# Panel 0 of the adjacency turned on chip for both chunks, one shared load semaphore per group, and a new order of PSUM reads in the output stage

A Trainium2 kernel in raw Bass, reviewed for correctness before it was run.

## The reference

~~~python
import numpy as np
import jax
import jax.numpy as jnp
def _softmax(x, axis=-1):
    return jax.nn.softmax(x, axis=axis)
def _gelu(x):
    return jax.nn.gelu(x, approximate=True)
def _silu(x):
    return jax.nn.silu(x)
def _sigmoid(x):
    return jax.nn.sigmoid(x)
def _layernorm(x, axis=-1, eps=1e-05):
    m = jnp.mean(x, axis=axis, keepdims=True)
    v = jnp.var(x, axis=axis, keepdims=True)
    return (x - m) / jnp.sqrt(v + eps)
def _scatter_add(tgt, idx, src, axis=0):
    return tgt.at[idx].add(src)
def _segment_sum(src, seg, n):
    return jax.ops.segment_sum(src, seg, n)
kernel_name = 'mk_adj_preln_d1_adj_r2_351932'
def setup_inputs(seed: int=0):
    np.random.seed(seed)
    _w = jnp.asarray
    def _rec_inputs():
        import jax
        import jax.numpy as jnp
        _gk = jax.random.key(seed)
        x = 0.0001732 + 1 * jax.random.normal(jax.random.fold_in(_gk, 1), (5120, 64), jnp.float32)
        _w = (1.0 + jnp.arange(5120, dtype=jnp.float32)) ** (-0.5)
        _w = _w / _w.mean()
        _pij = jnp.clip(0.00078125 * _w[:, None] * _w[None, :], 0.0, 1.0)
        _a = jax.random.uniform(jax.random.fold_in(_gk, 2), (5120, 5120)) < _pij
        _af = _a.astype(jnp.float32)
        _af = _af * jax.random.uniform(jax.random.fold_in(_gk, 3), (5120, 5120), jnp.float32, 0.05, 0.02)
        adj = _af
        return (x, adj)
    x, adj = _rec_inputs()
    def _L0_gnn_setup():
        import jax, jax.numpy as jnp
        import numpy as np
        N_USERS = 2048
        N_ITEMS = 3072
        EMB = 64
        LN_EPS = 1e-05
        key = jax.random.key(seed)
        ks = jax.random.split(key, 10)
        N = N_USERS + N_ITEMS
        ego = jax.random.normal(ks[0], (N, EMB), jnp.float32)
        adj = (jax.random.uniform(ks[1], (N, N), jnp.float32) < 0.01).astype(jnp.float32) * 0.02
        xav = float(np.sqrt(6.0 / (EMB + EMB)))
        W_u = jax.random.uniform(ks[2], (EMB, EMB), jnp.float32, -xav, xav)
        W_i = jax.random.uniform(ks[3], (EMB, EMB), jnp.float32, -xav, xav)
        diag_u = jax.random.uniform(ks[4], (N_USERS,), jnp.float32, 0.99, 1.01)
        diag_i = jax.random.uniform(ks[5], (N_ITEMS,), jnp.float32, 0.99, 1.01)
        par_u = jax.random.uniform(ks[6], (2,), jnp.float32, 0.0, 0.99)
        par_i = jax.random.uniform(ks[7], (2,), jnp.float32, 0.0, 0.99)
        ln_gamma = jnp.ones((EMB,), jnp.float32)
        ln_beta = jnp.zeros((EMB,), jnp.float32)
        return {'ego_embeddings': ego, 'adj': adj, 'W_u': W_u, 'diag_u': diag_u, 'par_u': par_u, 'W_i': W_i, 'diag_i': diag_i, 'par_i': par_i, 'ln_gamma': ln_gamma, 'ln_beta': ln_beta}
    _L0_gnn_all = _L0_gnn_setup()
    _L0_gnn_in = {k: v for k, v in _L0_gnn_all.items() if k in ('W_u', 'diag_u', 'par_u', 'W_i', 'diag_i', 'par_i', 'ln_gamma', 'ln_beta')}
    del _L0_gnn_all
    return {'x': x, 'adj': adj, 'L0_gnn_W_u': _L0_gnn_in['W_u'], 'L0_gnn_diag_u': _L0_gnn_in['diag_u'], 'L0_gnn_par_u': _L0_gnn_in['par_u'], 'L0_gnn_W_i': _L0_gnn_in['W_i'], 'L0_gnn_diag_i': _L0_gnn_in['diag_i'], 'L0_gnn_par_i': _L0_gnn_in['par_i'], 'L0_gnn_ln_gamma': _L0_gnn_in['ln_gamma'], 'L0_gnn_ln_beta': _L0_gnn_in['ln_beta']}
def reference(x, adj, L0_gnn_W_u, L0_gnn_diag_u, L0_gnn_par_u, L0_gnn_W_i, L0_gnn_diag_i, L0_gnn_par_i, L0_gnn_ln_gamma, L0_gnn_ln_beta):
    import jax
    import jax.numpy as jnp
    def _L0_gnn_ref(ego_embeddings, adj, W_u, diag_u, par_u, W_i, diag_i, par_i, ln_gamma, ln_beta):
        import jax, jax.numpy as jnp
        import numpy as np
        N_USERS = 2048
        N_ITEMS = 3072
        EMB = 64
        LN_EPS = 1e-05
        nu = diag_u.shape[0]
        res = ego_embeddings
        ego_u = ego_embeddings[:nu]
        ego_i = ego_embeddings[nu:]
        u = par_u[0] * par_u[1] * (diag_u[:, None] * ego_u @ W_u) + ego_u
        i = par_i[0] * par_i[1] * (diag_i[:, None] * ego_i @ W_i) + ego_i
        e = jnp.concatenate([u, i], axis=0)
        h = adj @ (adj.T @ e)
        mu = jnp.mean(h, axis=-1, keepdims=True)
        var = jnp.var(h, axis=-1, keepdims=True)
        out = (h - mu) * jax.lax.rsqrt(var + LN_EPS) * ln_gamma + ln_beta + res
        return out
    h = jnp.maximum(_layernorm(x, axis=-1), 0.0)
    x = x + _L0_gnn_ref(h, adj, L0_gnn_W_u, L0_gnn_diag_u, L0_gnn_par_u, L0_gnn_W_i, L0_gnn_diag_i, L0_gnn_par_i, L0_gnn_ln_gamma, L0_gnn_ln_beta)
    return x
_drawn_inputs = setup_inputs
def setup_inputs(seed=0):
    import zlib
    import numpy as np
    out = dict(_drawn_inputs(seed))
    spreads = {'L0_gnn_ln_gamma': (1.0, 0.2), 'L0_gnn_ln_beta': (0.0, 0.1)}
    factors = {'L0_gnn_diag_u': 8.0, 'L0_gnn_W_i': 2.924, 'L0_gnn_diag_i': 8.0}
    for name, (base, spread) in spreads.items():
        noise = np.random.default_rng([zlib.crc32(name.encode()), seed]).standard_normal(out[name].shape)
        drawn = base * np.exp(spread * noise) if base else spread * noise
        out[name] = jnp.asarray(drawn.astype(out[name].dtype))
    for name, factor in factors.items():
        out[name] = (out[name] * factor).astype(out[name].dtype)
    return out
~~~

## The kernel before

This version failed with a data race:

~~~text
PsumBankConflict: PSUM bank conflict (core 0): DVE READ(turn) and the earlier Activation READ(turn) both use PSUM bank 6, partitions 0-31, and nothing orders them: the earlier instruction is Activation instruction #142 and engine DVE is only synchronized with Activation instructions through #141. Two engines may not access one 2048-byte PSUM bank within the same 32-partition quadrant at the same time, reads included and whether or not their bytes overlap (here partitions 0-127 on Activation and 0-127 on DVE): the bank is one single-ported RAM per partition and the hardware does not arbitrate. On trn2 the NEFF runs to completion and NRT reports TRAINIUM_NC_ERROR_TYPE_PSUM_COLLISION (NRT_EXEC_COMPLETED_WITH_ERR, code 1004), a colliding read can return corrupted data and a colliding Activation or DVE write is mostly dropped; measured for every pairing of a PE write, an Activation read or write and a DVE read or write in one block, clean across quadrants and across banks. Order the two with a semaphore wait, or put them on different banks. (neuron-cc's scheduler fences such pairs, in a pass concourse does not run; Tile serializes the accesses to each PSUM bank.)
Prior Instruction I-568 : ACT Activation wait:S[s_var]>=4 out=[dt.float32@squares_set+512:[[1024, 128], [1, 512]]] in=[dt.float32@turn_set:[[1024, 128], [1, 512]], 0, 1, 0] func=ActivationFunctionType.Square  update:S[s_squares]++1
[cut]
~~~

~~~python
from contextlib import ExitStack
import concourse.bass as bass
from concourse import mybir
P = 128
N = 5120
D = 64
N_USERS = 2048
CHUNK = 512
PANELS = N // CHUNK
BLOCKS = CHUNK // P
GROUPS = N // (2 * CHUNK)
GT = 2 * BLOCKS
TILES = N // P
USER_GROUPS = N_USERS // (2 * CHUNK)
TURNS = GROUPS * BLOCKS // 2
LAST = PANELS - 1
LAST_LOADED = (0, 1, 2, 3, 4)
LAST_TURNED = [m for m in range(GROUPS) if m not in LAST_LOADED]
LN_EPS = 1e-5
F32 = mybir.dt.float32
BF16 = mybir.dt.bfloat16
ALU = mybir.AluOpType
ACT = mybir.ActivationFunctionType
AX = mybir.AxisListType
def gnn_layer(nc, x, adj_rows, adj_cols, adj_last, w_u, w_i, diag, par_u, par_i, gamma, beta, out):
    ctx = ExitStack()
    with ctx:
        def sb(name, shape):
            return ctx.enter_context(nc.sbuf_tensor(name, shape, F32))
        def sem(name):
            return ctx.enter_context(nc.semaphore(name))
        turned = sb("turned", [P, 2, GROUPS, BLOCKS, CHUNK])
        direct = sb("direct", [P, GROUPS, BLOCKS, CHUNK])
        cols = sb("cols", [P, GROUPS, BLOCKS, CHUNK])
        xs = sb("xs", [P, TILES, D])
        e = sb("e", [P, TILES, D])
        ident = sb("ident", [P, P])
        centre = sb("centre", [P, P])
        wdiag = sb("wdiag", [P, 2, P])
        diag_s = sb("diag_s", [P, TILES])
        par = sb("par", [P, 2, 2])
        gamma_s = sb("gamma_s", [P, D])
        beta_s = sb("beta_s", [P, D])
        eps = sb("eps", [P, 1])
        centred = sb("centred", [P, 2, GT, D])
        squares = sb("squares", [P, 2, GT, D])
        scaled = sb("scaled", [P, 2, GT, D])
        mean = sb("mean", [P, 2, GT])
        var = sb("var", [P, 2, GT])
        rstd = sb("rstd", [P, 2, GT])
        across = sb("across", [P, 2, CHUNK])
        t_across = sb("t_across", [P, CHUNK])
        t = sb("t", [P, 2, BLOCKS, D])
        zeros = ctx.enter_context(nc.sbuf_tensor("zeros", [P, CHUNK], BF16))
        h_acc = ctx.enter_context(nc.psum_tensor("h_acc", [P, GROUPS, CHUNK], F32))
        t_acc = ctx.enter_context(nc.psum_tensor("t_acc", [P, CHUNK], F32))
        turn = ctx.enter_context(nc.psum_tensor("turn", [P, 2, CHUNK], F32))
        s_x = [sem(f"s_x{m}") for m in range(GROUPS)]
        s_diag = sem("s_diag")
        s_vectors = sem("s_vectors")
        s_w = sem("s_w")
        s_turned = [[sem(f"s_turned{a}{m}") for m in range(GROUPS)] for a in range(2)]
        s_direct = [sem(f"s_direct{m}") for m in range(GROUPS)]
        s_cols = [sem(f"s_cols{m}") for m in range(GROUPS)]
        s_eps = sem("s_eps")
        s_zero = sem("s_zero")
        s_ident = sem("s_ident")
        s_centre_part = sem("s_centre_part")
        s_centre = sem("s_centre")
        s_sum = sem("s_sum")
        s_mean = sem("s_mean")
        s_centred = sem("s_centred")
        s_squares = sem("s_squares")
        s_var = sem("s_var")
        s_std = sem("s_std")
        s_rstd = sem("s_rstd")
        s_scale = sem("s_scale")
        s_h = sem("s_h")
        s_dh = sem("s_dh")
        s_dh_across = sem("s_dh_across")
        s_dh_copied = sem("s_dh_copied")
        s_dhw = sem("s_dhw")
        s_dhw_copied = sem("s_dhw_copied")
        s_dhw_back = sem("s_dhw_back")
        s_e = sem("s_e")
        s_res_part = sem("s_res_part")
        s_res = sem("s_res")
        s_first_done = sem("s_first_done")
        s_group_done = sem("s_group_done")
        s_turn_full = [sem(f"s_turn_full{b}") for b in range(2)]
        s_turn_kept = [sem(f"s_turn_kept{b}") for b in range(2)]
        s_t_across = sem("s_t_across")
        s_t_back = sem("s_t_back")
        s_t = sem("s_t")
        s_o_across = sem("s_o_across")
        s_o_centred = sem("s_o_centred")
        s_o_gamma = sem("s_o_gamma")
        s_o_scaled = sem("s_o_scaled")
        s_o_done = sem("s_o_done")
        s_out = sem("s_out")
        def middle_steps(eng, step):
            with eng.Fori(0, PANELS // 2 - 1) as i:
                step(2 * i + 1, 1, i)
                step(2 * i + 2, 0, i + 1)
        def turned_groups(g):
            return LAST_TURNED if isinstance(g, int) and g == LAST else list(range(GROUPS))
        def turns_before(g, m):
            return TURNS * g + BLOCKS // 2 * turned_groups(g).index(m)
        def turned_loads(a, half):
            return half + 2 * a
        def rows_of(m):
            return slice(GT * m, GT * (m + 1))
        def by_tile(v, d=D):
            return v.unsqueeze(2).to_broadcast([P, GT, d])
        block = ctx.enter_context(nc.Block())
        @block.sync
        def _(sp):
            sp.dma_start(xs[:, 0:GT, :], x[:, 0:GT, :]).then_inc(s_x[0], 16)
            sp.dma_start(diag_s[:], diag).then_inc(s_diag, 16)
            for n, v in enumerate((par_u, par_i)):
                sp.dma_start(par[:, n, :], v.partition_broadcast(P)).then_inc(s_diag, 16)
            def load(where, what, signal):
                sp.dma_start(where.rearrange("p b c -> p (b c)"), what).then_inc(signal, 16)
            def load_cols(g, m):
                load(cols[:, m], adj_cols[g, m], s_cols[m])
            def step(g, a, half):
                for m in range(GROUPS):
                    sp.wait_ge(s_group_done, GROUPS * (g - 1) + m + 1)
                    load(turned[:, a, m], adj_rows[g, m, 0], s_turned[a][m])
                    load(direct[:, m], adj_rows[g, m, 1], s_direct[m])
                    load_cols(g - 1, m)
            for m in range(GROUPS):
                load(turned[:, 1, m], adj_rows[0, m, 0], s_turned[1][m])
                load(direct[:, m], adj_rows[0, m, 1], s_direct[m])
            middle_steps(sp, step)
            step(LAST, LAST % 2, LAST // 2)
            for m in range(GROUPS):
                sp.wait_ge(s_group_done, GROUPS * LAST + m + 1)
                if m in LAST_LOADED:
                    load(turned[:, 0, m], adj_last[LAST_LOADED.index(m)], s_turned[0][m])
                load_cols(LAST, m)
            for m in range(GROUPS):
                sp.wait_ge(s_o_done, m + 1)
                sp.dma_start(out[:, rows_of(m), :], xs[:, rows_of(m), :]).then_inc(s_out, 16)
            sp.wait_ge(s_out, 16 * GROUPS)
        @block.gpsimd
        def _(pool):
            nc.gpsimd.memset(eps[:], LN_EPS).then_inc(s_eps, 1)
            nc.gpsimd.memset(ident[:], 0.0).then_inc(s_zero, 1)
            nc.gpsimd.memset(wdiag[:], 0.0).then_inc(s_zero, 1)
            nc.gpsimd.memset(zeros[:], 0.0).then_inc(s_zero, 1)
            nc.gpsimd.memset(centre[:], 0.0).then_inc(s_zero, 1)
            pool.wait_ge(s_zero, 4)
            nc.gpsimd.affine_select(out=ident[:], in_=ident[:], compare_op=ALU.not_equal, fill=1.0, base=0,
                                    pattern=[[-1, P]], channel_multiplier=1).then_inc(s_ident, 1)
            for m in range(GROUPS):
                if m == 0:
                    pool.wait_ge(s_scale, 2)
                if m >= 2:
                    pool.wait_ge(s_dh_across, m - 1)
                pool.wait_ge(s_h, m + 1)
                nc.gpsimd.tensor_tensor(scaled[:, m % 2], e[:, rows_of(m), :], by_tile(diag_s[:, rows_of(m)]),
                                        ALU.mult).then_inc(s_dh, 1)
                nc.gpsimd.tensor_tensor(xs[:, rows_of(m), :], xs[:, rows_of(m), :], e[:, rows_of(m), :],
                                        ALU.add).then_inc(s_res_part, 1)
            pool.wait_ge(s_vectors, 32)
            for m in range(GROUPS):
                pool.wait_ge(s_res_part, m + 1)
                nc.gpsimd.tensor_tensor(xs[:, rows_of(m), :], xs[:, rows_of(m), :],
                                        beta_s[:].unsqueeze(1).to_broadcast([P, GT, D]),
                                        ALU.add).then_inc(s_res, 1)
            pool.wait_ge(s_res, GROUPS)
            for d in range(2):
                half = slice(D * d, D * (d + 1))
                nc.gpsimd.memset(centre[half, half], -1.0 / D).then_inc(s_centre_part, 1)
            pool.wait_ge(s_centre_part, 2)
            nc.gpsimd.affine_select(out=centre[:], in_=centre[:], compare_op=ALU.not_equal, fill=1.0 - 1.0 / D,
                                    base=0, pattern=[[-1, P]], channel_multiplier=1).then_inc(s_centre, 1)
        @block.scalar
        def _(act):
            for m in range(1, GROUPS):
                act.dma_start(xs[:, GT * m:GT * (m + 1), :], x[:, GT * m:GT * (m + 1), :]).then_inc(s_x[m], 16)
            act.wait_ge(s_zero, 4)
            for n, w in enumerate((w_u, w_i)):
                for d in range(2):
                    act.dma_start(wdiag[D * d:D * (d + 1), n, D * d:D * (d + 1)], w).then_inc(s_w, 16)
            act.dma_start(gamma_s[:], gamma.partition_broadcast(P)).then_inc(s_vectors, 16)
            act.dma_start(beta_s[:], beta.partition_broadcast(P)).then_inc(s_vectors, 16)
            def square(n):
                act.wait_ge(s_centred, n + 1)
                if n >= 2:
                    act.wait_ge(s_var, n - 1)
                nc.scalar.activation(squares[:, n % 2], centred[:, n % 2], ACT.Square).then_inc(s_squares, 1)
            def square_out(m):
                n = GROUPS + m
                act.wait_ge(s_o_centred, m + 1)
                act.wait_ge(s_var, n - 1)
                nc.scalar.activation(squares[:, n % 2], turn[:, m % 2].rearrange("p (k d) -> p k d", d=D),
                                     ACT.Square).then_inc(s_squares, 1)
            def std(n):
                act.wait_ge(s_var, n + 1)
                if n == 0:
                    act.wait_ge(s_eps, 1)
                nc.scalar.activation(var[:, n % 2], var[:, n % 2], ACT.Sqrt, bias=eps[:],
                                     scale=1.0 / D).then_inc(s_std, 1)
            def dh_across(m):
                act.wait_ge(s_dh_across, m + 1)
                if m >= 2:
                    act.wait_ge(s_dhw_back, m - 1)
                nc.scalar.copy(across[:, m % 2], h_acc[:, m]).then_inc(s_dh_copied, 1)
            def dhw_across(m):
                act.wait_ge(s_dhw, m + 1)
                nc.scalar.copy(across[:, m % 2], h_acc[:, m]).then_inc(s_dhw_copied, 1)
            def keep_turn(g, a, m, b):
                act.wait_ge(s_turn_full[b % 2], turns_before(g, m) + b // 2 + 1)
                nc.scalar.copy(turned[:, a, m, :, P * b:P * (b + 1)],
                               turn[:, b % 2].rearrange("p (k r) -> p k r", k=BLOCKS)
                               ).then_inc(s_turn_kept[b % 2], 1)
            def keep_t_across(g):
                act.wait_ge(s_first_done, g + 1)
                nc.scalar.copy(t_across[:], t_acc[:]).then_inc(s_t_across, 1)
            def step(g, a, half):
                for m in range(GROUPS):
                    if m == GROUPS - 1:
                        keep_t_across(g)
                    if m in turned_groups(g):
                        for b in range(1, BLOCKS, 2):
                            keep_turn(g, a, m, b)
            square(0)
            square(1)
            std(0)
            for b in range(2):
                keep_turn(0, 0, 0, b)
            dh_across(0)
            square(2)
            std(1)
            for b in range(2, BLOCKS):
                keep_turn(0, 0, 0, b)
            dhw_across(0)
            for b in range(BLOCKS):
                keep_turn(0, 0, 1, b)
            for m in range(GROUPS):
                if m + 3 < GROUPS:
                    square(m + 3)
                if m + 2 < GROUPS:
                    std(m + 2)
                if m + 1 < GROUPS:
                    dh_across(m + 1)
                if m + 2 < GROUPS:
                    for b in range(2):
                        keep_turn(0, 0, m + 2, b)
                if m + 1 < GROUPS:
                    dhw_across(m + 1)
                if m + 2 < GROUPS:
                    for b in range(2, BLOCKS):
                        keep_turn(0, 0, m + 2, b)
            keep_t_across(0)
            middle_steps(act, step)
            step(LAST, LAST % 2, LAST // 2)
            for m in range(GROUPS):
                act.wait_ge(s_group_done, GROUPS * PANELS + m + 1)
                if m >= 2:
                    act.wait_ge(s_o_centred, m - 1)
                nc.scalar.copy(across[:, m % 2], h_acc[:, m]).then_inc(s_o_across, 1)
                square_out(m)
                std(GROUPS + m)
        @block.vector
        def _(dve):
            def centre_rows(n, source):
                nc.vector.tensor_reduce(mean[:, n % 2], source, AX.X, ALU.add).then_inc(s_sum, 1)
                dve.wait_ge(s_sum, n + 1)
                nc.vector.tensor_scalar(mean[:, n % 2], mean[:, n % 2], 1.0 / D, None, ALU.mult).then_inc(s_mean, 1)
                dve.wait_ge(s_mean, n + 1)
                nc.vector.tensor_tensor(centred[:, n % 2], source, by_tile(mean[:, n % 2]),
                                        ALU.subtract).then_inc(s_centred, 1)
            def inverse_deviation(n):
                dve.wait_ge(s_squares, n + 1)
                nc.vector.tensor_reduce(var[:, n % 2], squares[:, n % 2], AX.X, ALU.add).then_inc(s_var, 1)
                dve.wait_ge(s_std, n + 1)
                nc.vector.reciprocal(rstd[:, n % 2], var[:, n % 2]).then_inc(s_rstd, 1)
                dve.wait_ge(s_rstd, n + 1)
                return by_tile(rstd[:, n % 2])
            def centre_x(m):
                dve.wait_ge(s_x[m], 16)
                centre_rows(m, xs[:, rows_of(m), :])
            def layer_input(m):
                r = inverse_deviation(m)
                nc.vector.scalar_tensor_tensor(e[:, rows_of(m), :], centred[:, m % 2], 0.0, r,
                                               ALU.max, ALU.mult).then_inc(s_h, 1)
            def embed(m):
                dve.wait_ge(s_dhw_back, m + 1)
                dve.wait_ge(s_res_part, m + 1)
                nc.vector.tensor_tensor(e[:, rows_of(m), :], h_acc[:, m].rearrange("p (k d) -> p k d", d=D),
                                        e[:, rows_of(m), :], ALU.add).then_inc(s_e, 1)
            def keep_turn(g, a, m, b):
                dve.wait_ge(s_turn_full[0], turns_before(g, m) + b // 2 + 1)
                nc.vector.tensor_copy(turned[:, a, m, :, P * b:P * (b + 1)],
                                      turn[:, 0].rearrange("p (k r) -> p k r", k=BLOCKS)
                                      ).then_inc(s_turn_kept[0], 1)
            def keep_t(g, a):
                dve.wait_ge(s_t_back, g + 1)
                nc.vector.tensor_reduce(t[:, a], t_acc[:].rearrange("p (b s d) -> p b d s", b=BLOCKS, s=2),
                                        AX.X, ALU.add).then_inc(s_t, 1)
            def step(g, a, half):
                for m in range(GROUPS):
                    if m in turned_groups(g):
                        keep_turn(g, a, m, 0)
                    if m == GROUPS - 1:
                        keep_t(g, a)
                    if m in turned_groups(g):
                        keep_turn(g, a, m, 2)
            centre_x(0)
            dve.wait_ge(s_diag, 48)
            for n, (lo, hi) in enumerate(((0, N_USERS // P), (N_USERS // P, TILES))):
                nc.vector.tensor_scalar(diag_s[:, lo:hi], diag_s[:, lo:hi], par[:, n, 0:1], par[:, n, 1:2],
                                        ALU.mult, ALU.mult).then_inc(s_scale, 1)
            for m in range(1, GROUPS + 2):
                if m < GROUPS:
                    centre_x(m)
                if m <= GROUPS:
                    layer_input(m - 1)
                if m >= 2:
                    embed(m - 2)
            keep_t(0, 0)
            middle_steps(dve, step)
            step(LAST, LAST % 2, LAST // 2)
            gamma_rows = gamma_s[:].unsqueeze(1).to_broadcast([P, GT, D])
            for m in range(GROUPS):
                n = GROUPS + m
                dve.wait_ge(s_o_centred, m + 1)
                if m == 0:
                    dve.wait_ge(s_vectors, 32)
                nc.vector.tensor_tensor(scaled[:, m % 2], turn[:, m % 2].rearrange("p (k d) -> p k d", d=D),
                                        gamma_rows, ALU.mult).then_inc(s_o_gamma, 1)
                r = inverse_deviation(n)
                dve.wait_ge(s_o_gamma, m + 1)
                nc.vector.tensor_tensor(scaled[:, m % 2], scaled[:, m % 2], r, ALU.mult).then_inc(s_o_scaled, 1)
                dve.wait_ge(s_o_scaled, m + 1)
                dve.wait_ge(s_res, m + 1)
                res = xs[:, rows_of(m), :].rearrange("p (s b) d -> p b s d", s=2)
                nc.vector.tensor_tensor(res, scaled[:, m % 2].rearrange("p (b s) d -> p b s d", s=2), res,
                                        ALU.add).then_inc(s_o_done, 1)
        @block.tensor
        def _(pe):
            def dh_turn(m):
                if m == 0:
                    pe.wait_ge(s_ident, 1)
                pe.wait_ge(s_dh, m + 1)
                for b in range(BLOCKS):
                    last = nc.tensor.transpose(h_acc[:, m, P * b:P * (b + 1)],
                                               scaled[:, m % 2, 2 * b:2 * b + 2, :].rearrange("p k d -> p (k d)"),
                                               ident[:])
                last.then_inc(s_dh_across, 1)
            def dh_weights(m):
                if m == 0:
                    pe.wait_ge(s_w, 64)
                pe.wait_ge(s_dh_copied, m + 1)
                nc.tensor.matmul(h_acc[:, m], wdiag[:, int(m >= USER_GROUPS)], across[:, m % 2],
                                 start=True, stop=True).then_inc(s_dhw, 1)
            def dhw_turn(m):
                pe.wait_ge(s_dhw_copied, m + 1)
                for b in range(BLOCKS):
                    last = nc.tensor.transpose(h_acc[:, m, P * b:P * (b + 1)],
                                               across[:, m % 2, P * b:P * (b + 1)], ident[:])
                last.then_inc(s_dhw_back, 1)
            def clear(m):
                pe.wait_ge(s_e, m + 1)
                nc.tensor.matmul(h_acc[:, m], zeros[:, 0:P], zeros[:], start=True, stop=False,
                                 skip_group_check=True)
            def first(g, buffer, loads, m):
                pe.wait_ge(s_turned[buffer][m], 16 * loads)
                pe.wait_ge(s_direct[m], 16 * (g + 1))
                for k in range(BLOCKS):
                    for s, rows in enumerate((turned[:, buffer, m, k], direct[:, m, k])):
                        last = nc.tensor.matmul(t_acc[D * s:D * (s + 1), :], e[:, GT * m + BLOCKS * s + k, :], rows,
                                                start=(m == 0 and k == 0),
                                                stop=(m == GROUPS - 1 and k == BLOCKS - 1))
                if m == GROUPS - 1:
                    last.then_inc(s_first_done, 1)
                return last
            def turn_blocks(g, buffer, m, blocks):
                for b in blocks:
                    before = turns_before(g, m) + b // 2
                    if not (isinstance(before, int) and before == 0):
                        pe.wait_ge(s_turn_kept[b % 2], before)
                    for k in range(BLOCKS):
                        last = nc.tensor.transpose(turn[:, b % 2, P * k:P * (k + 1)],
                                                   turned[:, buffer, m, k, P * b:P * (b + 1)], ident[:])
                    last.then_inc(s_turn_full[b % 2], 1)
            def second_waits(g, m):
                pe.wait_ge(s_cols[m], 16 * (g + 1))
                if m in turned_groups(g):
                    for b in range(2):
                        pe.wait_ge(s_turn_kept[b], turns_before(g, m) + 2)
                else:
                    pe.wait_ge(s_turned[0][m], 16 * (turned_loads(0, LAST // 2) + 1))
                if m == 0:
                    pe.wait_ge(s_t, g + 1)
            def second(g, a, m, blocks):
                for b in blocks:
                    if m in turned_groups(g):
                        chunk0 = turned[:, a, m, :, P * b:P * (b + 1)]
                    else:
                        chunk0 = turned[:, 0, m, b]
                    for s, rows in enumerate((chunk0, cols[:, m, b])):
                        last = nc.tensor.matmul(h_acc[D * s:D * (s + 1), m], t[:, a, b, :], rows, start=False,
                                                stop=(isinstance(g, int) and g == LAST and b == BLOCKS - 1),
                                                skip_group_check=True)
                return last
            def t_turn(g):
                pe.wait_ge(s_t_across, g + 1)
                for b in range(BLOCKS):
                    last = nc.tensor.transpose(t_acc[:, P * b:P * (b + 1)], t_across[:, P * b:P * (b + 1)], ident[:])
                    if isinstance(g, int) and g == 0 and b == 0:
                        last.then_inc(s_group_done, 1)
                last.then_inc(s_t_back, 1)
            def step(g, a, half):
                for m in range(GROUPS):
                    if m == 0:
                        pe.wait_ge(s_t, g)
                    first(g, a, turned_loads(a, half), m)
                    turns = m in turned_groups(g)
                    if turns:
                        turn_blocks(g, a, m, (0, 1))
                    second_waits(g - 1, m)
                    second(g - 1, 1 - a, m, (0, 1))
                    if m == GROUPS - 1:
                        t_turn(g)
                    if turns:
                        turn_blocks(g, a, m, (2, 3))
                    second(g - 1, 1 - a, m, (2, 3)).then_inc(s_group_done, 1)
            def out_turn(m):
                if m == 0:
                    pe.wait_ge(s_centre, 1)
                pe.wait_ge(s_o_across, m + 1)
                if m >= 2:
                    pe.wait_ge(s_squares, GROUPS + m - 1)
                    pe.wait_ge(s_o_gamma, m - 1)
                else:
                    pe.wait_ge(s_turn_kept[m], TURNS * LAST + BLOCKS // 2 * len(LAST_TURNED))
                for b in range(BLOCKS):
                    last = nc.tensor.matmul(turn[:, m % 2, P * b:P * (b + 1)],
                                            across[:, m % 2, P * b:P * (b + 1)], centre[:], start=True, stop=True)
                last.then_inc(s_o_centred, 1)
            pe.wait_ge(s_ident, 1)
            pe.wait_ge(s_turned[1][0], 16)
            turn_blocks(0, 1, 0, (0, 1))
            dh_turn(0)
            turn_blocks(0, 1, 0, (2, 3))
            dh_weights(0)
            dhw_turn(0)
            pe.wait_ge(s_turned[1][1], 16)
            turn_blocks(0, 1, 1, range(BLOCKS))
            for m in range(GROUPS):
                clear(m)
                last = first(0, 1, 1, m)
                if m + 1 < GROUPS:
                    last.then_inc(s_group_done, 1)
                    dh_turn(m + 1)
                if m + 2 < GROUPS:
                    pe.wait_ge(s_turned[1][m + 2], 16)
                    turn_blocks(0, 1, m + 2, (0, 1))
                if m + 1 < GROUPS:
                    dh_weights(m + 1)
                if m + 2 < GROUPS:
                    turn_blocks(0, 1, m + 2, (2, 3))
                if m + 1 < GROUPS:
                    dhw_turn(m + 1)
            t_turn(0)
            middle_steps(pe, step)
            step(LAST, LAST % 2, LAST // 2)
            for m in range(GROUPS):
                second_waits(LAST, m)
                second(LAST, LAST % 2, m, (0, 1))
                if m >= 1:
                    out_turn(m - 1)
                second(LAST, LAST % 2, m, (2, 3)).then_inc(s_group_done, 1)
            out_turn(GROUPS - 1)
def kernel(x, adj, L0_gnn_W_u, L0_gnn_diag_u, L0_gnn_par_u, L0_gnn_W_i, L0_gnn_diag_i, L0_gnn_par_i,
           L0_gnn_ln_gamma, L0_gnn_ln_beta):
    import concourse.bacc as bacc
    import numpy as np
    from concourse.bass_utils import run_bass_kernel_spmd
    def tiles(v):
        v = np.asarray(v)
        return np.ascontiguousarray(np.swapaxes(v.reshape(TILES, P, *v.shape[1:]), 0, 1))
    by_rows = np.asarray(adj).reshape(GROUPS, 2, BLOCKS, P, PANELS, CHUNK)
    by_cols = np.asarray(adj).reshape(GROUPS, 2, CHUNK, PANELS, BLOCKS, P)[:, 1]
    last_by_cols = np.asarray(adj).reshape(GROUPS, 2, CHUNK, PANELS, BLOCKS, P)[:, 0, :, LAST]
    arrays = {
        "x": tiles(x),
        "adj_rows": np.ascontiguousarray(by_rows.transpose(4, 0, 1, 3, 2, 5)).reshape(
            PANELS, GROUPS, 2, P, BLOCKS * CHUNK),
        "adj_cols": np.ascontiguousarray(by_cols.transpose(2, 0, 4, 3, 1)).reshape(
            PANELS, GROUPS, P, BLOCKS * CHUNK),
        "adj_last": np.ascontiguousarray(last_by_cols[list(LAST_LOADED)].transpose(0, 3, 2, 1)).reshape(
            len(LAST_LOADED), P, BLOCKS * CHUNK),
        "w_u": np.asarray(L0_gnn_W_u),
        "w_i": np.asarray(L0_gnn_W_i),
        "diag": tiles(np.concatenate([np.asarray(L0_gnn_diag_u), np.asarray(L0_gnn_diag_i)])),
        "par_u": np.asarray(L0_gnn_par_u),
        "par_i": np.asarray(L0_gnn_par_i),
        "gamma": np.asarray(L0_gnn_ln_gamma),
        "beta": np.asarray(L0_gnn_ln_beta),
    }
    nc = bacc.Bacc("TRN2", target_bir_lowering=False, num_devices=1)
    ins = [nc.dram_tensor(name, a.shape, F32, kind="ExternalInput").ap() for name, a in arrays.items()]
    out = nc.dram_tensor("out", (P, TILES, D), F32, kind="ExternalOutput").ap()
    gnn_layer(nc, *ins, out)
    got = run_bass_kernel_spmd(nc, [arrays], core_ids=[0]).results[0]["out"]
    return np.ascontiguousarray(np.swapaxes(got, 0, 1)).reshape(N, D)
~~~

## The change

The output stage now sums the squares before the Vector engine multiplies the centred rows by gamma, so the two readers of each `turn` bank follow one another. Panel 0's second chunk is no longer loaded in column layout. It is transposed from `direct` into `cols` beside the first chunk, which saves five large loads while the embedding is being computed. Turn counts, load counts and the sync engine's loop are renumbered, and the x loads share `s_cols` so that the waits keep their form.

~~~diff
--- before.py
+++ after.py
@@ -54,15 +54,15 @@
         zeros = ctx.enter_context(nc.sbuf_tensor("zeros", [P, CHUNK], BF16))
         h_acc = ctx.enter_context(nc.psum_tensor("h_acc", [P, GROUPS, CHUNK], F32))
         t_acc = ctx.enter_context(nc.psum_tensor("t_acc", [P, CHUNK], F32))
         turn = ctx.enter_context(nc.psum_tensor("turn", [P, 2, CHUNK], F32))
-        s_x = [sem(f"s_x{m}") for m in range(GROUPS)]
         s_diag = sem("s_diag")
         s_vectors = sem("s_vectors")
         s_w = sem("s_w")
         s_turned = [[sem(f"s_turned{a}{m}") for m in range(GROUPS)] for a in range(2)]
         s_direct = [sem(f"s_direct{m}") for m in range(GROUPS)]
         s_cols = [sem(f"s_cols{m}") for m in range(GROUPS)]
+        s_x = s_cols
         s_eps = sem("s_eps")
         s_zero = sem("s_zero")
         s_ident = sem("s_ident")
         s_centre_part = sem("s_centre_part")
@@ -104,9 +104,11 @@
                 step(2 * i + 2, 0, i + 1)
         def turned_groups(g):
             return LAST_TURNED if isinstance(g, int) and g == LAST else list(range(GROUPS))
         def turns_before(g, m):
-            return TURNS * g + BLOCKS // 2 * turned_groups(g).index(m)
+            return TURNS * (g + 1) + BLOCKS // 2 * turned_groups(g).index(m)
+        def turns_before_0(m, chunk):
+            return BLOCKS * m + BLOCKS // 2 * chunk
         def turned_loads(a, half):
             return half + 2 * a
         def rows_of(m):
             return slice(GT * m, GT * (m + 1))
@@ -121,20 +123,23 @@
                 sp.dma_start(par[:, n, :], v.partition_broadcast(P)).then_inc(s_diag, 16)
             def load(where, what, signal):
                 sp.dma_start(where.rearrange("p b c -> p (b c)"), what).then_inc(signal, 16)
             def load_cols(g, m):
-                load(cols[:, m], adj_cols[g, m], s_cols[m])
-            def step(g, a, half):
+                load(cols[:, m], adj_cols[g - 1, m], s_cols[m])
+            def step(g, a):
                 for m in range(GROUPS):
                     sp.wait_ge(s_group_done, GROUPS * (g - 1) + m + 1)
                     load(turned[:, a, m], adj_rows[g, m, 0], s_turned[a][m])
                     load(direct[:, m], adj_rows[g, m, 1], s_direct[m])
-                    load_cols(g - 1, m)
+                    if not (isinstance(g, int) and g == 1):
+                        load_cols(g - 1, m)
             for m in range(GROUPS):
                 load(turned[:, 1, m], adj_rows[0, m, 0], s_turned[1][m])
                 load(direct[:, m], adj_rows[0, m, 1], s_direct[m])
-            middle_steps(sp, step)
-            step(LAST, LAST % 2, LAST // 2)
+            step(1, 1)
+            with sp.Fori(1, PANELS // 2) as i:
+                step(2 * i, 0)
+                step(2 * i + 1, 1)
             for m in range(GROUPS):
                 sp.wait_ge(s_group_done, GROUPS * LAST + m + 1)
                 if m in LAST_LOADED:
                     load(turned[:, 0, m], adj_last[LAST_LOADED.index(m)], s_turned[0][m])
@@ -225,36 +230,35 @@
                         keep_t_across(g)
                     if m in turned_groups(g):
                         for b in range(1, BLOCKS, 2):
                             keep_turn(g, a, m, b)
+            def keep_turn_0(m, chunk, blocks):
+                for b in blocks:
+                    act.wait_ge(s_turn_full[b % 2], turns_before_0(m, chunk) + b // 2 + 1)
+                    where = (turned[:, 0, m, :, P * b:P * (b + 1)],
+                             cols[:, m, b].rearrange("p (k r) -> p k r", k=BLOCKS))[chunk]
+                    nc.scalar.copy(where, turn[:, b % 2].rearrange("p (k r) -> p k r", k=BLOCKS)
+                                   ).then_inc(s_turn_kept[b % 2], 1)
             square(0)
             square(1)
             std(0)
-            for b in range(2):
-                keep_turn(0, 0, 0, b)
+            keep_turn_0(0, 0, range(2))
             dh_across(0)
             square(2)
             std(1)
-            for b in range(2, BLOCKS):
-                keep_turn(0, 0, 0, b)
+            keep_turn_0(0, 0, range(2, BLOCKS))
             dhw_across(0)
-            for b in range(BLOCKS):
-                keep_turn(0, 0, 1, b)
+            keep_turn_0(0, 1, range(BLOCKS))
             for m in range(GROUPS):
                 if m + 3 < GROUPS:
                     square(m + 3)
                 if m + 2 < GROUPS:
                     std(m + 2)
                 if m + 1 < GROUPS:
                     dh_across(m + 1)
-                if m + 2 < GROUPS:
-                    for b in range(2):
-                        keep_turn(0, 0, m + 2, b)
-                if m + 1 < GROUPS:
+                    keep_turn_0(m + 1, 0, range(BLOCKS))
                     dhw_across(m + 1)
-                if m + 2 < GROUPS:
-                    for b in range(2, BLOCKS):
-                        keep_turn(0, 0, m + 2, b)
+                    keep_turn_0(m + 1, 1, range(BLOCKS))
             keep_t_across(0)
             middle_steps(act, step)
             step(LAST, LAST % 2, LAST // 2)
             for m in range(GROUPS):
@@ -272,19 +276,21 @@
                 nc.vector.tensor_scalar(mean[:, n % 2], mean[:, n % 2], 1.0 / D, None, ALU.mult).then_inc(s_mean, 1)
                 dve.wait_ge(s_mean, n + 1)
                 nc.vector.tensor_tensor(centred[:, n % 2], source, by_tile(mean[:, n % 2]),
                                         ALU.subtract).then_inc(s_centred, 1)
-            def inverse_deviation(n):
+            def sum_squares(n):
                 dve.wait_ge(s_squares, n + 1)
                 nc.vector.tensor_reduce(var[:, n % 2], squares[:, n % 2], AX.X, ALU.add).then_inc(s_var, 1)
+            def inverse_deviation(n):
                 dve.wait_ge(s_std, n + 1)
                 nc.vector.reciprocal(rstd[:, n % 2], var[:, n % 2]).then_inc(s_rstd, 1)
                 dve.wait_ge(s_rstd, n + 1)
                 return by_tile(rstd[:, n % 2])
             def centre_x(m):
                 dve.wait_ge(s_x[m], 16)
                 centre_rows(m, xs[:, rows_of(m), :])
             def layer_input(m):
+                sum_squares(m)
                 r = inverse_deviation(m)
                 nc.vector.scalar_tensor_tensor(e[:, rows_of(m), :], centred[:, m % 2], 0.0, r,
                                                ALU.max, ALU.mult).then_inc(s_h, 1)
             def embed(m):
@@ -326,9 +332,9 @@
             step(LAST, LAST % 2, LAST // 2)
             gamma_rows = gamma_s[:].unsqueeze(1).to_broadcast([P, GT, D])
             for m in range(GROUPS):
                 n = GROUPS + m
-                dve.wait_ge(s_o_centred, m + 1)
+                sum_squares(n)
                 if m == 0:
                     dve.wait_ge(s_vectors, 32)
                 nc.vector.tensor_tensor(scaled[:, m % 2], turn[:, m % 2].rearrange("p (k d) -> p k d", d=D),
                                         gamma_rows, ALU.mult).then_inc(s_o_gamma, 1)
@@ -377,17 +383,25 @@
                                                 stop=(m == GROUPS - 1 and k == BLOCKS - 1))
                 if m == GROUPS - 1:
                     last.then_inc(s_first_done, 1)
                 return last
-            def turn_blocks(g, buffer, m, blocks):
+            def turn_block(rows, b):
+                for k in range(BLOCKS):
+                    last = nc.tensor.transpose(turn[:, b % 2, P * k:P * (k + 1)], rows[:, k, P * b:P * (b + 1)],
+                                               ident[:])
+                last.then_inc(s_turn_full[b % 2], 1)
+            def turn_blocks(g, a, m, blocks):
                 for b in blocks:
-                    before = turns_before(g, m) + b // 2
-                    if not (isinstance(before, int) and before == 0):
+                    pe.wait_ge(s_turn_kept[b % 2], turns_before(g, m) + b // 2)
+                    turn_block(turned[:, a, m], b)
+            def turn_blocks_0(m, chunk, blocks):
+                if 0 in blocks:
+                    pe.wait_ge((s_turned[1][m], s_direct[m])[chunk], 16)
+                for b in blocks:
+                    before = turns_before_0(m, chunk) + b // 2
+                    if before:
                         pe.wait_ge(s_turn_kept[b % 2], before)
-                    for k in range(BLOCKS):
-                        last = nc.tensor.transpose(turn[:, b % 2, P * k:P * (k + 1)],
-                                                   turned[:, buffer, m, k, P * b:P * (b + 1)], ident[:])
-                    last.then_inc(s_turn_full[b % 2], 1)
+                    turn_block((turned[:, 1, m], direct[:, m])[chunk], b)
             def second_waits(g, m):
                 pe.wait_ge(s_cols[m], 16 * (g + 1))
                 if m in turned_groups(g):
                     for b in range(2):
@@ -436,37 +450,30 @@
                 if m >= 2:
                     pe.wait_ge(s_squares, GROUPS + m - 1)
                     pe.wait_ge(s_o_gamma, m - 1)
                 else:
-                    pe.wait_ge(s_turn_kept[m], TURNS * LAST + BLOCKS // 2 * len(LAST_TURNED))
+                    pe.wait_ge(s_turn_kept[m], TURNS * PANELS + BLOCKS // 2 * len(LAST_TURNED))
                 for b in range(BLOCKS):
                     last = nc.tensor.matmul(turn[:, m % 2, P * b:P * (b + 1)],
                                             across[:, m % 2, P * b:P * (b + 1)], centre[:], start=True, stop=True)
                 last.then_inc(s_o_centred, 1)
             pe.wait_ge(s_ident, 1)
-            pe.wait_ge(s_turned[1][0], 16)
-            turn_blocks(0, 1, 0, (0, 1))
+            turn_blocks_0(0, 0, range(2))
             dh_turn(0)
-            turn_blocks(0, 1, 0, (2, 3))
+            turn_blocks_0(0, 0, range(2, BLOCKS))
             dh_weights(0)
             dhw_turn(0)
-            pe.wait_ge(s_turned[1][1], 16)
-            turn_blocks(0, 1, 1, range(BLOCKS))
+            turn_blocks_0(0, 1, range(BLOCKS))
             for m in range(GROUPS):
                 clear(m)
                 last = first(0, 1, 1, m)
                 if m + 1 < GROUPS:
                     last.then_inc(s_group_done, 1)
                     dh_turn(m + 1)
-                if m + 2 < GROUPS:
-                    pe.wait_ge(s_turned[1][m + 2], 16)
-                    turn_blocks(0, 1, m + 2, (0, 1))
-                if m + 1 < GROUPS:
+                    turn_blocks_0(m + 1, 0, range(BLOCKS))
                     dh_weights(m + 1)
-                if m + 2 < GROUPS:
-                    turn_blocks(0, 1, m + 2, (2, 3))
-                if m + 1 < GROUPS:
                     dhw_turn(m + 1)
+                    turn_blocks_0(m + 1, 1, range(BLOCKS))
             t_turn(0)
             middle_steps(pe, step)
             step(LAST, LAST % 2, LAST // 2)
             for m in range(GROUPS):
@@ -484,16 +491,16 @@
     def tiles(v):
         v = np.asarray(v)
         return np.ascontiguousarray(np.swapaxes(v.reshape(TILES, P, *v.shape[1:]), 0, 1))
     by_rows = np.asarray(adj).reshape(GROUPS, 2, BLOCKS, P, PANELS, CHUNK)
-    by_cols = np.asarray(adj).reshape(GROUPS, 2, CHUNK, PANELS, BLOCKS, P)[:, 1]
+    by_cols = np.asarray(adj).reshape(GROUPS, 2, CHUNK, PANELS, BLOCKS, P)[:, 1, :, 1:]
     last_by_cols = np.asarray(adj).reshape(GROUPS, 2, CHUNK, PANELS, BLOCKS, P)[:, 0, :, LAST]
     arrays = {
         "x": tiles(x),
         "adj_rows": np.ascontiguousarray(by_rows.transpose(4, 0, 1, 3, 2, 5)).reshape(
             PANELS, GROUPS, 2, P, BLOCKS * CHUNK),
         "adj_cols": np.ascontiguousarray(by_cols.transpose(2, 0, 4, 3, 1)).reshape(
-            PANELS, GROUPS, P, BLOCKS * CHUNK),
+            PANELS - 1, GROUPS, P, BLOCKS * CHUNK),
         "adj_last": np.ascontiguousarray(last_by_cols[list(LAST_LOADED)].transpose(0, 3, 2, 1)).reshape(
             len(LAST_LOADED), P, BLOCKS * CHUNK),
         "w_u": np.asarray(L0_gnn_W_u),
         "w_i": np.asarray(L0_gnn_W_i),
~~~

## The check

The check is the build for the chip, then a run in the instruction-level simulator with its race detector on. The run must end, and the outputs must be finite and agree with the reference within bounds. The ways it can end:

A. it passes
B. a data race: two accesses to the same memory (SBUF, PSUM or DRAM) that nothing orders, a PSUM bank conflict among them
C. a semaphore race: a wait that different increments can meet, or an increment or clear that is not ordered with a wait and can change what the wait sees
D. deadlock or hang: instructions wait on each other for ever, whether the build finds the cycle, the simulator stops, or the run times out
E. NaN or inf turns up in an output or on the way
F. wrong values: finite, but they differ from the reference by more than the check allows
G. a read of memory that was never written or still holds another tile's data, or an access out of bounds
H. the build refuses the kernel: no space, an operand or instruction that the hardware rules do not allow, or a check of the builder such as low-precision accumulation
I. the chip stops the program with an error

## The review, before the run

**PSUM bank 6, the earlier failure.** ACT reads `turn` in `square_out(m)`, then DVE reads it for the gamma product. DVE now runs `sum_squares(n)` first, which waits `s_squares >= n+1`, and that increment sits on the ACT square itself. ACT had waited `s_o_centred >= m+1`, so PE's write is ordered before DVE's read through ACT. PE reuses the bank in `out_turn(m+2)` only after both `s_squares` and `s_o_gamma`. No cycle appears: `std(n)` needs `s_var`, which DVE raises before it waits on `s_std`.

**Turn counts.** Panel 0 makes 4 turns per bank per group (two chunks, two blocks each), 20 in all. `turns_before(1, 0)` is 10·2 = 20. Panels 1 to 8 add 10 each and reach 100, which is `TURNS * PANELS` in `out_turn`; `LAST_TURNED` is empty. `turns_before_0` gives 4m + 2·chunk, which matches the order on PE and ACT.

The doubtful use is `second_waits(0, m)`, which still calls `turns_before` and waits for 12 + 2m. Group m is complete at 4m + 4, and 4m + 4 ≤ 12 + 2m holds up to m = 4, where both are 20. PE has also already waited for 20 on both banks in `turn_blocks(1, ...)`.

**Engine handover on `s_turn_kept[0]`.** ACT raises it in panel 0 and DVE afterwards. DVE needs `s_turn_full[0] >= 21`, which PE raises only after seeing 20.

**Shared `s_cols`, the place that deserves the least trust.** The x load gives 16. `load_cols` then runs for panels 1 to 9, so panel g is present at 16(g+1), up to 160. For m ≥ 1 the first increment comes from ACT's queue and later ones from SP's. SP's first column load waits `s_group_done >= 6 + m`. That follows DVE's wait on x through `s_e`, and PE's wait for 16 through `second(0, m)`. No increment competes with an open wait.

**`cols` and `turned` in panel 0.** ACT writes `cols[:, m, b]` and `turned[:, 0, m]`, and PE reads them after the kept counts. SP overwrites both only after `second(0, m)`. Turns of group m precede `first(0, 1, 1, m)` in PE order, so the panel 1 loads into `turned[:, 1, m]` and `direct[:, m]`, released by `s_group_done >= m+1`, are safe. `turn_blocks_0` waits on `s_turned[1][m]` or `s_direct[m]` before reading.

**Layout.** The transpose yields `adj[1024m+512+128k+r, 128b+q]` at partition q, column 128k+r. That is the element the column load would have placed there. The slice `[:, 1, :, 1:]` gives nine panels, indexed by `adj_cols[g - 1, m]`, so LAST reads entry 8.

**SP loop.** `step(1, 1)` then i = 1..4 gives panels 2 to 9, with even panels in buffer 0. Buffer 1 receives six loads and buffer 0 four plus `adj_last`, matching `turned_loads`. The symbolic index 2i − 2 starts at 0.

**Deadlock in panel 0.** ACT and PE agree: turns (0,1), dh, turns (2,3), weights, second chunk; then per group dh, chunk 0, weights, chunk 1. `square(m+3)` needs `centre_x(m+3)`, which follows `embed(m)` on DVE. That needs `s_dhw_back >= m+1`, already reachable from ACT's previous pass. `std(m+2)` needs `sum_squares(m+2)`, whose squares exist.

**Tail.** `s_group_done` is 5 + 45 = 50 before the last panel, and ACT waits for 50 + m + 1.

**Numerics and space.** All data but the BF16 `zeros` is fp32, empty rows give exact zeros with eps in the root, and allocations are unchanged.

Remaining doubt: one semaphore fed by two DMA queues, and a loop starting at 1 with a negative constant in its index.

A 0.80, B 0.05, C 0.05, D 0.03, E 0.01, F 0.02, G 0.01, H 0.03, I 0.00

Forecast: A

## The result

The version passed the check.

## Why

The pass rests on one repaired pair of readers and on several counts that were renumbered together. Only the first has a failing run beside it.

**PSUM bank 6.** The earlier report names an Activation read with `wait:S[s_var]>=4` and a DVE read. `square_out(m)` waits `s_var >= GROUPS + m - 1`, so 4 means m = 0. In front of the gamma product DVE then had `dve.wait_ge(s_o_centred, m + 1)`, which PE's write meets, and for m = 0 a wait on the `s_vectors` loads; neither waits for the ACT square, so the product could read the bank beside it. Now `sum_squares(n)` comes first and waits `s_squares >= n + 1`; that increment sits on the ACT square. PE refills the bank only after `s_squares` and `s_o_gamma`. Putting the gamma product back in front of `sum_squares` with its old wait would restore the reported conflict.

**The moved wait brings no cycle.** ACT's `std(n)` waits `s_var`, raised inside `sum_squares(n)`. DVE waits `s_std` only later, in `inverse_deviation(n)`.

**Turn counts.** Panel 0 turns two chunks of four blocks per group, four turns per bank per group and 20 per bank in all. `TURNS * (g + 1)` starts panel 1 at 20; panels 1 to 8 add 10 each, which gives the 100 of `TURNS * PANELS`. `second_waits(0, m)` asks for 12 + 2m, where group m is complete at 4m + 4, so it never asks for too little. It costs no extra wait, since `turn_blocks` has already waited for at least 20 on both banks. Had the count stayed `TURNS * g`, DVE's first wait of panel 1 would have asked for 11 on `s_turn_full[0]`, a value panel 0 had already passed, and it could have read an unfinished turn (not run).

**ACT hands bank 0 of `turn` to DVE.** DVE's first turn of panel 1 waits for 21 on `s_turn_full[0]`. PE raises that only after seeing 20 on `s_turn_kept[0]`, hence after ACT's last panel 0 read of that bank.

**`s_x = s_cols`.** The x load supplies the 16 that the dropped column load used to supply, so `16 * (g + 1)` still holds: nine column loads follow and the total is 160. With a private `s_x` and the waits left alone, PE would stop in `second_waits(0, m)`, ahead of the `s_group_done` increment on `second(0, m)`. SP's column load for panel 1 waits for that increment, so the two would wait for ever (not run).

The sharing is also safe in flight. SP issues a column load for group m only after PE's previous `second` on that group. PE had waited there for the full earlier count, so no two loads on one `s_cols[m]` overlap.

**Buffers.** Turns of group m from `turned[:, 1, m]` and `direct[:, m]` precede `first(0, 1, 1, m)` on PE, and the overwriting loads wait on a later `s_group_done`. `cols[:, m]` is overwritten only after `second(0, m)`, because step 1 skips `load_cols`.

**Layout.** ACT puts row 128k + r of the chunk at column 128k + r of `cols[:, m, b]`. That is where the dropped load put it.

**Not settled.** The evidence does not show whether the saved loads make the kernel faster. The report on the earlier version covers one pair and says nothing of what followed it.

## On a chip

The pass says nothing of time on the chip, where ACT now makes twice as many panel 0 copies out of `turn` in place of five column loads; nothing shown measures that. The bank rule that failed before is a measured trn2 behaviour according to the tool message and the Trainium skill's page on PSUM, and the semaphore chain in the code respects it. No run on a chip is shown.

## The review in hindsight

The forecast was right. The deciding step was the first paragraph: it found that `sum_squares(n)` waits `s_squares >= n+1`, that this increment sits on the ACT square, and that PE's write reaches DVE through ACT. It then looked for a cycle through `std(n)` and found none.

The work on the odd wait in `second_waits(0, m)` was also sound. It compared 12 + 2m with 4m + 4 and showed that PE had already passed 20.

One gap is real. The review named the shared `s_cols` as the least trusted place and argued that no increment competes with an open wait. It placed the first column load after PE's wait for the 16 of the x load, but did not carry that argument to the later column loads, and left "one semaphore fed by two DMA queues" as a doubt. The code closes it: each column load waits on `s_group_done`, which follows a PE wait for the full previous count.

## What to carry to other kernels

When two engines read one PSUM bank, look for a wait between the two reads; a shared wait on the writer does not order them, and the earlier run failed on exactly that. When a stage changes how many increments it makes, recount every wait that uses the same formula, including those on other engines and those that now ask for more than they need. When loads share a semaphore and a wait asks for less than their total, show that no later load is issued before that wait, or another wait for the full earlier count, has been met: the Trainium skill's page on DMA says that increments of two loads in flight can meet one wait early.
